# A change to a kernel

A Trainium2 kernel in raw Bass. Each change is traced through the code before it is run; then its result is given, and at the end why.

## The inputs

From the reference program:

~~~python
kernel_name = 'mk_decoder_postln_d2_seqx_r8_53abc7'
~~~

The reference program's inputs, by name, type and shape:

~~~text
x: float32 [32, 64, 256]
ctx_2048: float32 [32, 64, 256]
L0_attn_Wq: float32 [256, 256]
L0_attn_Wk: float32 [256, 256]
L0_attn_Wv: float32 [256, 256]
L0_attn_Wo: float32 [256, 256]
L0_attn_gamma: float32 [16]
L0_attn_beta: float32 [16]
L0_xattn_q_w: float32 [256, 256]
L0_xattn_q_b: float32 [256]
L0_xattn_k_w: float32 [256, 256]
L0_xattn_k_b: float32 [256]
L0_xattn_v_w: float32 [256, 256]
L0_xattn_v_b: float32 [256]
L0_xattn_k_img_w: float32 [256, 256]
L0_xattn_k_img_b: float32 [256]
L0_xattn_v_img_w: float32 [256, 256]
L0_xattn_v_img_b: float32 [256]
L0_xattn_o_w: float32 [256, 256]
L0_xattn_o_b: float32 [256]
L0_xattn_norm_q_w: float32 [256]
L0_xattn_norm_k_w: float32 [256]
L0_xattn_norm_k_img_w: float32 [256]
L0_ffn_Wg: float32 [16, 256]
L0_ffn_W1: float32 [16, 176, 256]
L0_ffn_W3: float32 [16, 176, 256]
L0_ffn_W2: float32 [16, 256, 176]
L0_ffn_Ws1: float32 [352, 256]
L0_ffn_Ws3: float32 [352, 256]
L0_ffn_Ws2: float32 [256, 352]
L1_attn_Wq: float32 [256, 256]
L1_attn_Wk: float32 [256, 64]
L1_attn_Wv: float32 [256, 64]
L1_attn_Wo: float32 [256, 256]
L1_xattn_Wq: float32 [256, 256]
L1_xattn_Wk: float32 [256, 256]
L1_xattn_Wv: float32 [256, 256]
L1_ffn_rw1: float32 [256, 128]
L1_ffn_rw2: float32 [128, 8]
L1_ffn_w1: float32 [8, 256, 1024]
L1_ffn_b1: float32 [8, 1024]
L1_ffn_w2: float32 [8, 1024, 256]
L1_ffn_b2: float32 [8, 256]
~~~

## The kernel

This version passes the check below. Parts that the changes do not touch are left out, as marked.

~~~python
import concourse.bass as bass
from concourse import mybir
from contextlib import ExitStack
import numpy as np
F32 = mybir.dt.float32
BF16 = mybir.dt.bfloat16
U32 = mybir.dt.uint32
ACT = mybir.ActivationFunctionType
ALU = mybir.AluOpType
AX = mybir.AxisListType.X
BATCH, SEQ, DIM = 32, 64, 256
TOKENS = BATCH * SEQ
P = 128
TILES = TOKENS // P
TG = 4
GROUPS = TILES // TG
GTOK = TG * P
KC = DIM // P
PER = P // SEQ
GSEQ = TG * PER
E0, I0, SHARED = 16, 176, 2
EALL = E0 + SHARED
# ... lines 23 to 28 left out
HS, SC = SHARED * I0, 3
class Steps:
    def __init__(self, sem, k=0):
        self.sem, self.k = sem, k
# ... lines 33 to 40 left out
def product(nc, dst, stills, movings):
    n = len(stills)
    for i in range(n):
        last = nc.tensor.matmul(dst, stills[i], movings[i], start=i == 0, stop=i == n - 1)
    return last
def chunks(x, t):
    return [x[:, m, t * P:(t + 1) * P] for m in range(KC)]
class Count:
    def __init__(self, es, nc, name, per=1, step=1, counted=None):
        self.per, self.step = per, step
        self.sem, self.base = (counted.sem, counted.base + counted.total) if counted else (
            es.enter_context(nc.semaphore(name)), 0)
        self.total = PAIRS * per * step
    def at(self, i, k=0):
        return self.base + (i * self.per + k + 1) * self.step
class Banks:
    def __init__(self, es, nc, name, banks, uses):
# ... lines 58 to 60 left out
        self.full = es.enter_context(nc.semaphore(name + "full"))
        self.emptied = {e: es.enter_context(nc.semaphore(name + "emptied" + e)) for e in "AD"}
        self.next = 0
    def bank(self, use):
        return self.banks[self.place[use] % len(self.banks)]
# ... lines 66 to 68 left out
    def before_fill(self, pe, use):
        i = self.place[use]
        assert i == self.next, (use, self.uses[self.next])
        self.next += 1
        if i >= len(self.banks):
            pe.wait_ge(*self.done(i - len(self.banks)))
    def wait_full(self, engine, use):
        engine.wait_ge(self.full, self.place[use] + 1)
    def wait_emptied(self, engine, use):
        engine.wait_ge(*self.done(self.place[use]))
def busy(nc, bank, block, n, blocks=4):
    dst = bank[:, 0:blocks * P].rearrange("p (c k) -> p c k", k=P)
    for _ in range(n):
        nc.tensor.matmul(dst, block, block.unsqueeze(1).broadcast_to([P, blocks, P]), start=True, stop=True)
PAIRS = TILES // 2
PTOK = 2 * P
RG = 4
# ... lines 86 to 98 left out
def layer0(nc, es, io, fx):
    PJ, SB, OB = fx.PJ, fx.SB, fx.OB
    X, XTA = fx.X, fx.XT
    ROUNDS = PAIRS + 2
    def inputs_of(g):
        return {name: [(name, g, i) for i in range(n)] for name, n in
                (("la_q", 2), ("la_k", 2), ("la_var", 1), ("la_v", 2), ("xa_k", 2), ("xa_ks", 1), ("xa_kb", 1),
                 ("xa_v", 2))}
    fill = {(i, s): [] for i in range(-1, ROUNDS) for s in range(4)}
    for g in range(GROUPS):
        n, i = inputs_of(g), 2 * (g - 1)
        if g == 0:
            fill[-1, 0] += n["la_q"] + n["la_k"] + n["la_var"] + n["la_v"]
            fill[0, 0] += n["xa_k"]
            fill[0, 1] += n["xa_ks"]
            fill[0, 2] += n["xa_kb"]
            fill[0, 3] += n["xa_v"]
        else:
            fill[i, 0] += n["la_q"]
            fill[i, 1] += n["la_k"]
            fill[i, 2] += n["la_var"]
            fill[i + 1, 0] += n["la_v"]
# ... lines 121 to 130 stand in the diff
               "xa_v": "D", "la_otr": "A", "la_out": "D", "xa_xtr": "A", "xa_q": "A", "xa_qs": "D", "xa_otr": "A",
               "xa_out": "D", "r_xtr": "A", "r_logit": "D"}
    def la(i):
        return i < PAIRS
    def xa(i):
        return 0 <= i - 1 < PAIRS
    def router(i):
        return 0 <= i - 2 < PAIRS
    uses = list(fill[-1, 0])
    for i in range(ROUNDS):
        uses += fill[i, 0]
        uses += [("r_xtr", i - 2)] * router(i)
        uses += fill[i, 1]
# ... lines 144 to 153 left out
    pj = Banks(es, nc, "l0_pj_", PJ, [(u, emptier[u[0]]) for u in uses])
    def sem(name):
        return es.enter_context(nc.semaphore("l0_" + name))
# ... lines 157 to 161 left out
    ls_full, xs_full, pt_full = count("ls_full"), count("xs_full"), count("pt_full", RG)
    ls_used, xs_used, pt_used = count("ls_used", RG), count("xs_used", RG), count("pt_used", RG)
    lw_ready, xw_ready = count("lw_ready", RG), count("xw_ready", RG)
    lo_full, lo_done, xo_full, xo_done = (count(n, 2) for n in ("lo_full", "lo_done", "xo_full", "xo_done"))
    fx.first_counts = {"pt_full": pt_full, "pt_used": pt_used, "lo_full": lo_full, "lo_done": lo_done,
                       "xo_full": xo_full, "xo_done": xo_done}
# ... lines 168 to 171 left out
    with ExitStack() as mem:
        def sb(name, shape):
            return mem.enter_context(nc.sbuf_tensor("l0_" + name, shape, F32))
        wqk, wv = sb("wqk", [P, KC, 2 * DIM]), sb("wv", [P, KC, DIM])
# ... lines 176 to 181 left out
        XTIN, CT = fx.inputs[:, 0], fx.inputs[:, 1]
        QM, KL = sb("QM", [P, 2, KC, GSEQ, 2, SEQ]), sb("KL", [P, 2, KC, GTOK])
        KX, V, V2 = (sb("KX", [P, 2, KC, GSEQ, 2, SEQ]), sb("V", [P, 2, TG, H16, 2 * 17]),
                     sb("V2", [P, 2, TG, PER, 8, 2 * 17]))
        SQ, SQK = sb("SQ", [P, 2 * KC, GTOK]), sb("SQK", [P, KC, GTOK])
        KR, RKB = sb("KR", [P, KC, GTOK]), sb("RKB", [P, GTOK])
        dq, tk, rk2 = sb("dq", [P, 2, TG, H16]), sb("tk", [P, TG, H16]), sb("rk2", [P, TG, H16])
        ks = sb("ks", [P, TG])
        W, WX, WT = sb("W", [P, RG, 4 * P]), sb("WX", [P, RG, 4 * P]), sb("WT", [P, RG, 4, P])
        O, OT, O2, OT2 = sb("O", [P, 2, DIM]), sb("OT", [P, KC, PTOK]), sb("O2", [P, 2, DIM]), sb("OT2", [P, KC, PTOK])
        XT = sb("XT", [P, KC, PTOK])
        SQQ, QX, qs = sb("SQQ", [P, KC, PTOK]), sb("QX", [P, KC, PTOK]), sb("qs", [P, 2, 2])
        mx, den = sb("mx", [P, RG, 8]), sb("den", [P, 2, H16])
# ... lines 195 to 200 stand in the diff
            @block.sync
            def _(sp):
                sp.dma_start(wnat[:, 0], io["la_wq"].rearrange("(m p) i -> p m i", p=P)).then_inc(ld_w, 16)
# ... lines 204 to 216 stand in the diff
                        "(t p) d -> p t d", p=P)).then_inc(ld_x.sem, 16)
                for i, n in enumerate(("qb", "kb", "nq", "nk")):
                    sp.dma_start(vecs[:, i], io[n]).then_inc(ld_n, 16)
                for dst, src in ((vb, io["vb"]), (ob, io["ob"])):
                    sp.dma_start(dst[:], src).then_inc(ld_n, 16)
                for dst, src in ((wv, io["la_wv"]), (wo, io["la_wo"]), (xwq, io["xa_wq"]), (xwk, io["xa_wk"]),
                                 (xwv, io["xa_wv"]), (xwo, io["xa_wo"]), (wg, io["wg"])):
                    sp.dma_start(dst[:], src.rearrange("(m p) o -> p m o", p=P)).then_inc(ld_n, 16)
                def zero(dst, done, n):
                    sp.dma_start(dst.rearrange("(n p) d -> p n d", p=P),
                                 fx.zeros[:].unsqueeze(1).broadcast_to([P, n, DIM])).then_inc(done, 16)
# ... lines 228 to 259 stand in the diff
            def _(pool):
                nc.gpsimd.memset(V[:], 0.0).then_inc(zeroed, 1)
                nc.gpsimd.memset(V2[:], 0.0).then_inc(zeroed, 1)
# ... lines 263 to 286 left out
                pool.wait_ge(fx.ready, fx.READY)
                pool.wait_ge(ld_n, NLOADS)
                pool.wait_ge(folded, 5)
                for i in range(ROUNDS):
                    if i == PAIRS - 2:
                        pj.wait_full(pool, ("xa_v", GROUPS - 1, 1))
                        nc.gpsimd.memset(fx.S13[:, :, :, HS:], 0.0)
                        nc.gpsimd.memset(fx.S2[:, SC - 1, :], 0.0).then_inc(fx.padded, 1)
                    if la(i):
                        norm_root(i, 0, ln1_stats, ln1_root)
                    for s in range(4):
                        for name, g, _ in fill[i, s]:
# ... lines 299 to 302 left out
                            elif name == "xa_kb":
# ... lines 304 to 312 left out
                    if xa(i):
                        norm_root(i - 1, 1, ln2_stats, ln2_root)
            @block.scalar
            def _(act):
                act.wait_ge(fx.ready, fx.READY)
                act.wait_ge(folded, 5)
                act.wait_ge(zeroed, 3)
                def inputs(i, s):
                    for use in fill[i, s]:
                        name, g, m = use
                        if name == "kv":
# ... lines 324 to 332 stand in the diff
                            for a in range(2):
                                last = nc.scalar.activation(
                                    QM[:, g % 2, m, :, a, :], pj.bank(use)[:].rearrange("p (s q) -> p s q", s=GSEQ),
                                    ACT.Identity, bias=cbp[:, a:a + 1], scale=par[:, a:a + 1])
                            last.then_inc(pj.emptied["A"], 1)
                        elif name == "la_k":
                            pj.wait_full(act, use)
                            nc.scalar.activation(SQ[:, KC + m, :], pj.bank(use)[:], ACT.Square, bias=cbp[:, 2:3])
                            nc.scalar.activation(KL[:, g % 2, m, :], pj.bank(use)[:], ACT.Identity,
                                                 bias=cbp[:, 2:3]).then_inc(pj.emptied["A"], 1)
                        elif name == "xa_k":
                            pj.wait_full(act, use)
                            if g:
                                act.wait_ge(kx_full.sem, kx_full.at(g - 1))
                            nc.scalar.activation(SQK[:, m, :], pj.bank(use)[:], ACT.Square, bias=cols[:, 1, m:m + 1])
                            nc.scalar.activation(KR[:, m, :], pj.bank(use)[:], ACT.Identity,
                                                 bias=cols[:, 1, m:m + 1]).then_inc(pj.emptied["A"], 1)
                        elif name == "xa_kb":
                            pj.wait_full(act, use)
                            nc.scalar.activation(RKB[:], pj.bank(use)[:], ACT.Copy).then_inc(pj.emptied["A"], 1)
                def turned_pair(use, dst):
                    pj.wait_full(act, use)
                    nc.scalar.activation(dst.rearrange("p m (t q) -> p t m q", t=2),
                                         pj.bank(use)[:].rearrange("p (t m q) -> p t m q", t=2, m=KC),
                                         ACT.Copy).then_inc(pj.emptied["A"], 1)
                def exps(j, which):
                    act.wait_ge(q_root.sem, q_root.at(j))
                    for r in which:
# ... lines 361 to 364 left out
                        last.then_inc(xw_ready.sem, 1)
                inputs(-1, 0)
                for i in range(ROUNDS):
# ... lines 368 to 373 left out
                    if router(i):
                        turned_pair(("r_xtr", i - 2), XTA[:, :, (i - 2) * PTOK:(i - 1) * PTOK])
                    if xa(i):
                        exps(j, (0, 1))
                    inputs(i, 1)
                    if la(i):
                        use = ("la_otr", i)
                        pj.wait_full(act, use)
                        nc.scalar.activation(OT[:].rearrange("p a (c q) -> p c a q", c=2 * PER),
                                             pj.bank(use)[:].rearrange("p (c a q) -> p c a q", c=2 * PER, a=2),
                                             ACT.Copy).then_inc(pj.emptied["A"], 1)
                    inputs(i, 2)
                    if xa(i):
                        exps(j, (2, 3))
                        for r in range(RG):
                            act.wait_ge(pt_full.sem, pt_full.at(j, r))
                            nc.scalar.activation(WT[:, r].rearrange("p c q -> p (c q)"), SB[r][:],
                                                 ACT.Copy).then_inc(pt_used.sem, 1)
                    inputs(i, 3)
                    if la(i):
                        turned_pair(("xa_xtr", i), XT[:])
                    if xa(i):
                        turned_pair(("xa_otr", j), OT2[:])
                    if la(i):
# ... lines 398 to 403 left out
                        last.then_inc(pj.emptied["A"], 1)
            @block.vector
            def _(dve):
                own = fx.dve_steps
                nc.vector.memset(O[:, 0, 0:P], 1.0).then_inc(idle, 1)
                dve.wait_ge(fx.ready, fx.READY)
# ... lines 410 to 429 left out
                def inputs(i, s):
                    for use in fill[i, s]:
# ... lines 432 to 436 left out
                        if name == "la_var":
                            nc.vector.tensor_scalar(dq[:, g % 2].rearrange("p t h -> p (t h)"), got[:, 0:4 * H16],
                                                    EPS_LN, 16.0 * EPS_LN * EPS_LN, ALU.mult, ALU.add)
                            nc.vector.tensor_scalar(tk[:].rearrange("p t h -> p (t h)"), got[:, 4 * H16:8 * H16],
                                                    1.0 / D16, EPS_LN, ALU.mult, ALU.add).then_inc(pj.emptied["D"], 1)
                            pj.wait_emptied(dve, use)
                            own(dve, nc.vector.reciprocal(rk2[:], tk[:]))
                        elif name == "la_v":
# ... lines 445 to 454 left out
                            last.then_inc(pj.emptied["D"], 1)
                        elif name == "xa_ks":
                            nc.vector.tensor_scalar(ks[:], got[:, 0:TG], DIM * EPS_RMS, None,
                                                    ALU.add).then_inc(pj.emptied["D"], 1)
                        else:
# ... lines 460 to 466 left out
                            last.then_inc(pj.emptied["D"], 1)
                def outputs(p, full, done, to, extra):
                    for t in range(2):
                        dve.wait_ge(full.sem, full.at(p, t))
# ... lines 471 to 480 left out
                def moments(use, p, n, stats):
                    pj.wait_full(dve, use)
                    both = X[:, pair_tiles(p), :]
                    nc.vector.tensor_tensor(both, pj.bank(use)[:].rearrange("p (t d) -> p t d", t=2), both,
                                            ALU.add).then_inc(pj.emptied["D"], 1)
# ... lines 486 to 508 left out
                for i in range(ROUNDS):
# ... lines 510 to 527 left out
                    if router(i):
                        use = ("r_logit", i - 2)
                        pj.wait_full(dve, use)
                        nc.vector.tensor_copy(fx.LG[:, pair_tiles(i - 2), :], pj.bank(use)[:, 0:2 * E0].rearrange(
                            "p (t e) -> p t e", t=2)).then_inc(pj.emptied["D"], 1)
# ... lines 533 to 545 left out
                    if la(i):
                        use = ("xa_qs", i)
                        pj.wait_full(dve, use)
                        nc.vector.tensor_scalar(qs[:, i % 2], pj.bank(use)[:, 0:2], DIM * EPS_RMS, None,
                                                ALU.add).then_inc(pj.emptied["D"], 1)
# ... lines 551 to 553 left out
            def _(pe):
                pe.wait_ge(idle, 1)
                busy(nc, PJ[0], O[:, 0, 0:P], 3)
                pe.wait_ge(fx.ready, fx.READY)
# ... lines 558 to 578 left out
                def variances(g, t):
                    bank = pj.bank(("la_var", g, 0))
                    for s in range(PER):
                        for m in range(KC):
                            for a in range(2):
                                at = t * H16 + 8 * m + s
                                tok = slice(t * P + s * SEQ, t * P + (s + 1) * SEQ)
                                nc.tensor.matmul(bank[a * SEQ:(a + 1) * SEQ, at:at + 7:2], SQ[:, m, tok],
                                                 fx.hm16[:, a:8:2], start=True, stop=True)
                    for m in range(KC):
                        at = 4 * H16 + t * H16 + 8 * m
# ... lines 590 to 617 stand in the diff
                            last = product(nc, bank[:], [xwk[:, m, n * P:(n + 1) * P] for m in range(KC)],
                                           [CT[:, m, :] for m in range(KC)])
                        elif name == "xa_ks":
                            pj.wait_emptied(pe, ("xa_k", g, 1))
                            for t in range(TG):
                                last = product(nc, bank[:, t:t + 1], chunks(SQK, t), [fx.ones[:, 0:1]] * KC)
                        elif name == "xa_kb":
                            pe.wait_ge(k_root.sem, k_root.at(g))
                            for t in range(TG):
                                last = nc.tensor.matmul(bank[:, t * P:(t + 1) * P], ks[:, t:t + 1].broadcast_to([P, P]),
                                                        fx.ident[:], start=True, stop=True)
# ... lines 629 to 638 left out
                        last.then_inc(pj.full, 1)
                def turn_pair(use, src):
# ... lines 641 to 644 left out
                    last.then_inc(pj.full, 1)
                def out_pair(use, turned, w):
# ... lines 647 to 650 left out
                    last.then_inc(pj.full, 1)
                inputs(-1, 0)
                for i in range(ROUNDS):
                    j = i - 1
                    g, gx = i // 2, j // 2
                    if la(i):
                        pj.wait_emptied(pe, ("la_k", g, 1))
                        if i >= 2:
                            pe.wait_ge(pt_used.sem, pt_used.at(i - 2, RG - 1))
# ... lines 660 to 663 left out
                    if xa(i):
                        pj.wait_emptied(pe, ("xa_q", j))
                        pe.wait_ge(kx_full.sem, kx_full.at(gx))
                        if la(i):
                            pe.wait_ge(ls_used.sem, ls_used.at(i, RG - 1))
                        else:
                            pe.wait_ge(pt_used.sem, pt_used.at(j - 1, RG - 1))
# ... lines 671 to 675 left out
                    if la(i):
                        pe.wait_ge(lw_ready.sem, lw_ready.at(i, RG - 1))
                        pj.wait_emptied(pe, ("la_v", g, 1))
# ... lines 679 to 689 left out
                    inputs(i, 1)
# ... lines 691 to 693 left out
                    if router(i):
                        use = ("r_logit", i - 2)
                        pj.before_fill(pe, use)
                        pj.wait_emptied(pe, ("r_xtr", i - 2))
                        for t in range(2):
                            last = product(nc, pj.bank(use)[:, t * E0:(t + 1) * E0], chunks(XTA, 2 * (i - 2) + t),
                                           [wg[:, m, :] for m in range(KC)])
                        last.then_inc(pj.full, 1)
# ... lines 702 to 724 stand in the diff
                        pj.wait_emptied(pe, ("xa_v", gx, 1))
                        if la(i):
                            pe.wait_ge(lo_done.sem, lo_done.at(i, 1))
                        for t in range(2):
# ... lines 729 to 741 left out
                    if la(i):
# ... lines 743 to 748 left out
                        last.then_inc(pj.full, 1)
# ... lines 750 to 752 left out
                    if la(i):
# ... lines 754 to 758 left out
                        last.then_inc(pj.full, 1)
I32 = mybir.dt.int32
class Route:
# ... lines 762 to 778 left out
        self.need, self.key, self.exp, self.rank, self.after = (sb(n, [P, 1]) for n in
                                                                ("need", "key", "exp", "rank", "after"))
        self.diag, self.less = sb("diag", [P, P]), sb("less", [P, P])
        self.vals, self.req, self.last = sb("vals", [P, 3, slot_tiles]), sb("req", [P, TILES]), sb("last", [P, 1])
        self.table = sb("table", [P, 3, slot_tiles], I32)
        self.tslot, self.texp, self.tneed = (self.table[:, i, :] for i in range(3))
        self.ready = sb("ready", [P, TILES], I32)
        sem = lambda n: es.enter_context(nc.semaphore(x + n))
# ... lines 787 to 880 left out
    def order_on_dve(self, nc, dve, slot_no, ident, tile_row, key_bank, table_bank, fill=None, fills=((), ())):
# ... lines 882 to 924 left out
    def ready_on_dve(self, nc, dve, ident, req_bank, ready_bank, ahead, fill=None, fills=((), ())):
# ... lines 926 to 949 left out
        v.tensor_copy(self.ready[:], ready_bank[:, 0:TILES]).then_inc(self.placed, 1)
    def ready_on_pe(self, nc, pe, ones, ident, req_bank, ready_bank, between=None):
        pe.wait_ge(self.steps.sem, self.req_step)
        nc.tensor.transpose(req_bank[0:TILES, 0:P], self.req[:], ident[:]).then_inc(self.counted, 1)
# ... lines 954 to 959 left out
def tile_pipeline(engine, step, n, visits=(), done=0):
    for at, visit in (*visits, (n - PEEL, None)):
# ... lines 962 to 979 left out
def add_rows(nc, pool, fx, t, own, fetch=None):
# ... lines 981 to 984 left out
        last = nc.gpsimd.tensor_scalar(rows[:, k], rows[:, k], fx.wt0[:, t, k:k + 1], 1.0, ALU.mult, ALU.mult)
# ... lines 986 to 993 left out
        self.wq, self.wk, self.wv = sb("wq", [P, KC, DIM]), sb("wk", [P, KC, DIM]), sb("wv", [P, KC, SEQ])
# ... lines 995 to 1023 left out
def moe0(nc, es, io, fx):
# ... lines 1025 to 1028 left out
    with ExitStack() as mem:
        def sb(name, shape, dt=F32):
            return mem.enter_context(nc.sbuf_tensor("m0_" + name, shape, dt))
        def sem(name):
            return es.enter_context(nc.semaphore("m0_" + name))
# ... lines 1034 to 1036 left out
        S13, S2 = fx.S13, fx.S2
# ... lines 1038 to 1043 left out
        ld_sh, ld_w, padded = fx.ld_sh, sem("ld_w"), fx.padded
# ... lines 1045 to 1055 left out
        with nc.Block() as block:
            @block.sync
            def _(sp):
                for b in range(2):
                    sp.sem_inc(stored[b], 16)
                sp.wait_ge(fx.slots_zeroed, 32)
                for m in range(KC):
                    sp.dma_start(W13[:, m], io["w13"][m, :, 0:E0, :]).then_inc(ld_w, 16)
                sp.dma_start(W2A[:], io["w2"][0:P, 0:E0, :]).then_inc(ld_w, 16)
                sp.wait_ge(padded, 2)
                sp.dma_start(W2B[0:KI], io["w2"][P:I0, 0:E0, :]).then_inc(ld_w, 16)
                sp.wait_ge(r.placed, 2)
                def load(j, b, checked=None):
                    if checked is not None:
                        need = sp.value_load(r.tneed[0:1, bass.ds(checked, 1)], min_val=1, max_val=TILES)
                    s = sp.value_load(r.tslot[0:1, bass.ds(j, 1)], min_val=0, max_val=NT - 1)
                    sp.wait_ge(t_full, j + 1)
                    if checked is not None:
                        sp.wait_ge(in_place, need)
                    sp.dma_start(XG[:, b, :].unsqueeze(1), slots[:, bass.ds(s, 1), :]).then_inc(ld_x[b], 16)
# ... lines 1076 to 1096 left out
            def _(pool):
                nc.gpsimd.memset(HT, 0.0)
                nc.gpsimd.memset(W2B[:], 0.0).then_inc(padded, 1)
# ... lines 1100 to 1106 left out
                pool.wait_ge(fx.slots_zeroed, 32)
# ... lines 1108 to 1129 left out
                def may_fetch(t):
                    pool.wait_ge(y_used, pool.value_load(r.ready[0:1, t:t + 1], min_val=3, max_val=NT + 2))
# ... lines 1132 to 1148 left out
            def _(act):
                act.wait_ge(padded, 2)
                for g in range(GROUPS):
                    for c in range(SC):
# ... lines 1153 to 1158 left out
                        nc.scalar.activation(US[:, n % 2, :], BT[1][:], ACT.Copy).then_inc(sh_used, 1)
# ... lines 1160 to 1183 left out
                def step(j, b, ahead):
                    if follows(ahead, 3):
                        rows(j + 3, b + 3)
                    if follows(ahead, 2):
                        silu(j + 2, b + 2)
                    if follows(ahead, 1):
                        turned_product(j + 1, b + 1)
                    store(j, b)
                def load(j, b):
                    need = act.value_load(r.tneed[0:1, j:j + 1], min_val=1, max_val=TILES)
                    s = act.value_load(r.tslot[0:1, j:j + 1], min_val=0, max_val=NT - 1)
                    act.wait_ge(t_full, j + 1)
                    act.wait_ge(in_place, need)
                    act.dma_start(XG[:, b, :].unsqueeze(1), slots[:, bass.ds(s, 1), :]).then_inc(ld_x[b], 16)
# ... lines 1198 to 1212 left out
            def _(dve):
# ... lines 1214 to 1232 left out
                def product(j, b):
                    dve.wait_ge(gate, j + 1)
                    nc.vector.tensor_tensor(H[:, b % 2, :], BU[b % 2][:, I0:IW], SG[:, b % 2, :],
                                            ALU.mult).then_inc(h_done, 1)
                def step(j, b, ahead):
                    if follows(ahead, 2):
                        product(j + 2, b + 2)
                    dve.wait_ge(y_full, j + 1)
                    dve.wait_ge(stored[b % 2], 8 * (j + (2 - b % 2)))
                    nc.vector.tensor_copy(Y[:, b % 2, :], BY[b % 2][:, 0:DIM]).then_inc(y_used, 1)
# ... lines 1243 to 1247 left out
            def _(pe):
# ... lines 1249 to 1299 left out
                def step(j, b, ahead):
                    if follows(ahead, 3):
                        rows(j + 3, (b + 3) % 4)
                    if follows(ahead, 2):
                        gate_up(j + 2, b + 2)
                    if follows(ahead, 1):
                        turn_product(j + 1, b + 1)
                    e = expert(j)
                    if not follows(ahead, 2):
                        pe.wait_ge(y_used, j - 1)
                    pe.wait_ge(ht_used, j + 1)
                    nc.tensor.matmul(BY[b % 2][:, 0:DIM], HT[:, b % 2, 0, :], W2A[:, bass.ds(e, 1), :],
                                     start=True, stop=False)
                    nc.tensor.matmul(BY[b % 2][:, 0:DIM], HT[:, b % 2, 1, :], W2B[:, bass.ds(e, 1), :],
                                     start=False, stop=True).then_inc(y_full, 1)
# ... lines 1315 to 1328 left out
def layer1(nc, es, io, fx):
    PJ, SB, OB, X = fx.PJ, fx.SB, fx.OB, fx.X
    ROUNDS = range(-1, PAIRS + 2)
# ... lines 1332 to 1349 left out
    pj = Banks(es, nc, "l1_pj_", PJ, [(u, "D" if u[0] in ("sa_out", "xb_out", "xb_q", "r1_logit") else "A") for u in uses])
    def sem(name):
        return es.enter_context(nc.semaphore("l1_" + name))
# ... lines 1353 to 1359 left out
    pt_full, pt_used, lo_full, lo_done, xo_full, xo_done = (
        count(n, fx.first_counts[n].per, counted=fx.first_counts[n]) for n in (
            "pt_full", "pt_used", "lo_full", "lo_done", "xo_full", "xo_done"))
# ... lines 1363 to 1370 left out
    with ExitStack() as mem:
        def sb(name, shape, dt=F32):
            return mem.enter_context(nc.sbuf_tensor("l1_" + name, shape, dt))
        first = fx.l1
        wq, wk, wv, wo, xwq = first.wq, first.wk, first.wv, first.wo, first.xwq
# ... lines 1376 to 1378 left out
        XT = sb("XT", [P, KC, PTOK])
        QS, KMS = sb("QS", [P, KC, PTOK]), sb("KMS", [P, KC, 2 * PER, 2, SEQ])
        VS, VX = sb("VS", [P, 2, 2, PER, 8, 2 * 17]), sb("VX", [P, 2, 2, H32, 2 * 9])
        W, WT = sb("W", [P, RG, 4 * P]), sb("WT", [P, RG, 4, P])
        WX = sb("WX", [P, 2, RG, KC, 4, SEQ])
        O2, O, OT = sb("O2", [P, 2, DIM]), fx.GA[:, 1, 0:2], fx.GA[:, 1, 2:4]
        OT2 = sb("OT2", [P, 2, 2, PER, SEQ])
        SQ, SQK = sb("SQ", [P, 2, DIM]), sb("SQK", [P, 2, DIM])
# ... lines 1387 to 1392 left out
        def xtr(p):
            lo = max(p - 1, 0) * PTOK
# ... lines 1395 to 1397 left out
        with nc.Block() as block:
            @block.sync
            def _(sp):
                def keys_and_values(p):
                    for n in range(2):
                        sp.dma_start(KV[:, p % 2, n], fx.kv[p * PTOK:(p + 1) * PTOK, n * DIM:(n + 1) * DIM].rearrange(
                            "(t p) d -> p t d", p=P)).then_inc(fx.ld_kc[p % 2], 16)
# ... lines 1405 to 1413 left out
            def _(pool):
# ... lines 1415 to 1462 left out
            def _(act):
# ... lines 1464 to 1576 left out
            def _(dve):
# ... lines 1578 to 1681 left out
            def _(pe):
# ... lines 1683 to 1865 left out
def moe1(nc, es, io, fx):
    NS, CH = fx.NS1, I1 // P
    E2 = 2 * E1
    HC, WB, CHECKED = CH // 2, 4, 12
    AHEAD, LAG, POOL_WRITES = 2, 2, PAIRS - 2
    with ExitStack() as mem:
        def sb(name, shape):
            return mem.enter_context(nc.sbuf_tensor("m1_" + name, shape, F32))
        def sem(name):
            return es.enter_context(nc.semaphore("m1_" + name))
        X = fx.X
# ... lines 1877 to 1879 left out
        w1, w2 = sb("w1", [P, WB, KC, I1]), fx.w2
# ... lines 1881 to 1906 left out
        with nc.Block() as block:
            @block.sync
            def _(sp):
# ... lines 1910 to 1917 left out
                def load(j, b, checked):
                    if checked:
                        need = sp.value_load(r.tneed[0:1, bass.ds(j, 1)], min_val=1, max_val=TILES)
                    s = slot(j)
                    sp.wait_ge(t_full, j + 1)
                    if checked:
                        sp.wait_ge(in_place, need)
                    sp.dma_start(XG[:, b, :].unsqueeze(1), slots[:, bass.ds(s, 1), :]).then_inc(ld_x[b], 16)
# ... lines 1926 to 1933 left out
                def step(j, b, ahead, checked=False):
                    if follows(ahead, 6):
                        load(j + 6, (b + 2) % 4, checked)
                    if follows(ahead, WB):
                        load_w1(j + WB, b, 2 * j + 4)
                    s = slot(j)
                    sp.wait_ge(stored[(b + 1) % 2], 8 * j + (16 if b % 2 == 0 else 24))
                    sp.sem_inc(finished, 1)
                    sp.wait_ge(y_used, j + 1)
                    sp.dma_start(rows_out[:, bass.ds(s, 1), :], Y[:, b % 2, :].unsqueeze(1)).then_inc(stored[b % 2], 16)
# ... lines 1944 to 1958 left out
            def _(pool):
# ... lines 1960 to 2002 left out
            def _(act):
# ... lines 2004 to 2017 left out
                def step(j, b, ahead):
                    if follows(ahead, 2):
                        rows(j + 2, b)
                    if follows(ahead, 1):
                        gelu(j + 1, b + 1)
                    act.wait_ge(y_full, j + 1)
                    act.wait_ge(stored[b % 2], 8 * (j + (2 - b % 2)))
                    nc.scalar.activation(Y[:, b % 2, :], BY[b % 2][:, 0:DIM], ACT.Copy).then_inc(y_used, 1)
                def load(j):
                    need = act.value_load(r.tneed[0:1, j:j + 1], min_val=1, max_val=TILES)
                    s = act.value_load(r.tslot[0:1, j:j + 1], min_val=0, max_val=NS - 1)
                    act.wait_ge(in_place, need)
                    act.dma_start(XG[:, j, :].unsqueeze(1), slots[:, bass.ds(s, 1), :]).then_inc(ld_x[j], 16)
# ... lines 2031 to 2047 left out
            def _(dve):
# ... lines 2049 to 2120 left out
            def _(pe):
# ... lines 2122 to 2162 left out
                def up(j, b):
                    pe.wait_ge(t_used, j + 1)
                    pe.wait_ge(ld_w1[b], 8 * (j - b) + 32)
                    for i in range(2):
                        pe.wait_ge(h_gelu, 2 * j + i + 1)
                        for c in range(HC):
                            for m in range(KC):
                                lo = (i * HC + c) * P
# ... lines 2171 to 2174 left out
                def step(j, b, ahead):
                    if follows(ahead, 2):
                        rows(j + 2, (b + 2) % 4)
                    if follows(ahead, 1):
                        up(j + 1, (b + 1) % 4)
                    e = expert(j)
                    for i in range(2):
                        pe.wait_ge(h_gelu, 2 * j + i + 3)
                        for c in range(i * HC, (i + 1) * HC):
                            last = nc.tensor.matmul(BY[b % 2][:, 0:DIM], HT[:, b % 2, c, :],
                                                    w2[:, bass.ds(e, 1), c, :], start=c == 0, stop=c == CH - 1)
                    last.then_inc(y_full, 1)
# ... lines 2187 to 2200 left out
def decoder(nc, io):
    es = ExitStack()
    with es:
        fx = Fixed()
        def sb(name, shape):
            return es.enter_context(nc.sbuf_tensor(name, shape, F32))
        banks = [es.enter_context(nc.psum_tensor(f"bank{i}", [P, 512], F32)) for i in range(8)]
        fx.PJ, fx.SB, fx.OB = banks[0:2], banks[2:6], banks[6:8]
        fx.ident, fx.ones = sb("ident", [P, P]), sb("ones", [P, P])
        fx.cmask = sb("cmask", [P, SEQ])
        fx.cneg = sb("cneg", [P, SEQ])
        fx.hm16 = sb("hm16", [P, 8])
        fx.hm8 = sb("hm8", [P, 16])
        fx.neghalf, fx.epsln, fx.epsrms = sb("neghalf", [P, 1]), sb("epsln", [P, 1]), sb("epsrms", [P, 1])
        fx.NS0 = (TOKENS * TOP0 + E0 * (P - 1)) // P
        fx.NS1 = (TOKENS * TOP1 + E1 * (P - 1)) // P
        rows = fx.NS0 * P
        fx.xs, fx.ys = (nc.dram_tensor(n, (rows, DIM), F32).ap() for n in ("xs", "ys"))
        fx.xs1, fx.ys1 = (nc.dram_tensor(n, (rows, DIM), F32).ap() for n, rows in
                          (("xs1", fx.NS1 * P), ("ys1", fx.NS1 * P)))
        fx.kv = nc.dram_tensor("kv", (TOKENS, 2 * DIM), F32).ap()
        fx.kv_kept, fx.ld_kc = ([es.enter_context(nc.semaphore(f"{n}{b}")) for b in range(2)] for n in ("kv_kept", "ld_kc"))
        fx.tri = sb("tri", [P, NGRP, NGRP])
        fx.last_first = sb("last_first", [P, E0])
        fx.before = sb("before", [P, P])
        fx.thresholds = sb("thresholds", [P, TILES])
        fx.tile_row = sb("tile_row", list(io["tile_row"].shape))
        fx.slot_no = sb("slot_no", [P, 2])
        fx.dve_steps, fx.pool_steps = (Steps(es.enter_context(nc.semaphore(n))) for n in ("dve_steps", "pool_steps"))
        fx.slots_zeroed = es.enter_context(nc.semaphore("slots_zeroed"))
        fx.slots_zeroed1 = es.enter_context(nc.semaphore("slots_zeroed1"))
        fx.LG1 = sb("LG1", [P, TILES, E1])
        early = es.enter_context(ExitStack())
        fx.zeros, fx.LG = (early.enter_context(nc.sbuf_tensor(n, shape, F32, side="right")) for n, shape in (
            ("zeros", [P, DIM]), ("LG", [P, TILES, E0])))
        fx.inputs, fx.S2 = (early.enter_context(nc.sbuf_tensor(n, shape, F32, side="right")) for n, shape in (
            ("inputs", [P, 2, KC, GTOK]), ("S2", [P, SC, DIM])))
        fx.S13 = fx.inputs[:].rearrange("p a m t -> p (a m t)")[:, 0:KC * 2 * SC * P].rearrange(
            "p (m i h) -> p m i h", m=KC, i=2)
        fx.HT = fx.inputs[:].rearrange("p a m t -> p (a m t)")[:, KC * 2 * SC * P:].rearrange(
            "p (b c t) -> p b c t", b=2, c=2)
        fx.padded, fx.ld_sh = (es.enter_context(nc.semaphore(n)) for n in ("padded", "ld_sh"))
        (fx.pos0, fx.wt0), (fx.pos1, fx.wt1) = (
            (es.enter_context(nc.sbuf_tensor(n + "pos", [P, TILES, k], U32)), sb(n + "wt", [P, TILES, k]))
            for n, k in (("r0_", TOP0), ("r1_", TOP1)))
        fx.ready = es.enter_context(nc.semaphore("constants"))
        fx.READY = 15 * 16
        with nc.Block() as block:
            @block.scalar
            def _(act):
# ... lines 2251 to 2256 left out
        fx.X, fx.GA = sb("X", [P, TILES, DIM]), sb("GA", [P, 2, TOP0, DIM])
        with ExitStack() as turned:
            fx.XT = turned.enter_context(nc.sbuf_tensor("XT", [P, KC, TOKENS], F32))
# ... lines 2260 to 2263 left out
            fx.w2 = es.enter_context(nc.sbuf_tensor("w2", [P, E1, I1 // P, DIM], F32, side="right"))
# ... lines 2265 to 2267 left out
def layouts(a):
# ... lines 2269 to 2299 left out
    kv = np.concatenate([a["L1_xattn_Wk"], a["L1_xattn_Wv"]])
# ... lines 2301 to 2304 left out
    w13 = np.concatenate(both, 1)
    ar["w13"] = w13.transpose(2, 0, 1).reshape(KC, P, EALL, 2 * I0)
    w2 = np.concatenate([a["L0_ffn_W2"], a["L0_ffn_Ws2"].reshape(DIM, SHARED, I0).transpose(1, 0, 2)])
# ... lines 2308 to 2321 left out
    io = {}
    for name, v in arrays.items():
        io[name] = nc.dram_tensor("in_" + name, v.shape, mybir.dt.from_np(v.dtype), kind="ExternalInput").ap()
# ... lines 2325 to 2328 left out
~~~

## The check

Each version is built for the chip and then run in the instruction-level simulator with its race detector on. The run must end, and the outputs must be finite and agree with the reference within bounds. A version can fail by a data race, a semaphore race, a deadlock, NaN or inf, wrong values, a read of memory that it has not written, or a refusal by the build. The simulator fills memory that was never written with NaN and refuses most reads of bytes that still belong to an earlier tile.

## Change 1, to the kernel above

~~~diff
--- before.py
+++ after.py
@@ -121,10 +121,15 @@
             fill[i + 1, 1] += n["xa_k"]
             fill[i + 1, 2] += n["xa_ks"]
             fill[i + 1, 3] += n["xa_kb"] + n["xa_v"]
-    kv_tiles = iter(range(TILES))
-    for i, counts in ((PAIRS - 2, (1, 1, 1, 1)), (PAIRS - 1, (1, 2, 1, 1)), (PAIRS, (2, 1, 1, 1)), (PAIRS + 1, (2, 0, 0, 0))):
+    kv_tiles = iter(("kv", t, 0) for t in range(TILES))
+    among = {0: ("la_v", 0, 0)}
+    for g in range(1, GROUPS):
+        front, among[g] = next(kv_tiles), next(kv_tiles)
+        fill[2 * (g - 1), 2] = [front] + fill[2 * (g - 1), 2] + [among[g]]
+    KV_EARLY = 2 * (GROUPS - 1)
+    for i, counts in ((PAIRS - 2, (2, 1, 1, 1)), (PAIRS - 1, (2, 1, 1, 1)), (PAIRS, (0, 0, 0, 0))):
         for s, n in enumerate(counts):
-            fill[i, s] += [("kv", next(kv_tiles), 0) for _ in range(n)]
+            fill[i, s] += [next(kv_tiles) for _ in range(n)]
     def context_at(p):
         return 16 * (p // 2 + 1 + (p % 2 == 0))
     emptier = {"kv": "A", "la_q": "A", "la_k": "A", "la_var": "D", "la_v": "D", "xa_k": "A", "xa_ks": "D", "xa_kb": "A",
@@ -195,6 +200,8 @@
         st, mv, rs = sb("st", [P, 2, 2, 6]), sb("mv", [P, 2, 2, 2]), sb("rs", [P, 2, 2])
         kvw = fx.GA[:, 0].rearrange("p k d -> p (k d)").rearrange("p (m o) -> p m o", m=KC)
         KC_T = fx.GA[:, 1].rearrange("p k d -> p (k d)").rearrange("p (b m t) -> p b m t", b=2, m=KC)
+        def kv_staged(t):
+            return (XTA[:, t % 2, TOKENS - GTOK:] if t < KV_EARLY else SQK[:, t % 2, :])
         wnat = SQ[:].rearrange("p (n m) o -> p n m o", n=2)[:, :, :, 0:DIM]
         vecs = KR[:].rearrange("p m (v d) -> p (m v) d", d=DIM)
         with nc.Block() as block:
@@ -204,13 +211,10 @@
                 sp.dma_start(wnat[:, 1], io["la_wk"].rearrange("(m p) i -> p m i", p=P)).then_inc(ld_w, 16)
                 sp.dma_start(centre[:], io["centre"]).then_inc(ld_w, 16)
                 sp.dma_start(gb[:], io["gb"]).then_inc(ld_w, 16)
-                def load(g):
-                    if g:
-                        pj.wait_full(sp, ("la_v", g - 1, 1))
+                def load_channels(g):
                     sp.dma_start(XTIN, io["xT"][:, g * GTOK:(g + 1) * GTOK].rearrange(
                         "(m p) t -> p m t", p=P)).then_inc(ld_xt.sem, 16)
-                    if g:
-                        pj.wait_full(sp, ("xa_v", g - 1, 1))
+                def load_context(g):
                     sp.dma_start(CT, io["cT"][:, g * GTOK:(g + 1) * GTOK].rearrange(
                         "(m p) t -> p m t", p=P)).then_inc(ld_c.sem, 16)
                     sp.dma_start(X[:, g * TG:(g + 1) * TG, :], io["x"][g * GTOK:(g + 1) * GTOK, :].rearrange(
@@ -228,32 +232,44 @@
                 def context(p):
                     sp.dma_start(KC_T[:, p % 2], io["cT"][:, p * PTOK:(p + 1) * PTOK].rearrange(
                         "(m p) t -> p m t", p=P)).then_inc(fx.ld_kc[p % 2], 16)
-                load(0)
-                load(1)
-                sp.wait_ge(fx.ready, fx.READY)
-                zero(fx.xs, fx.slots_zeroed, fx.NS0)
-                load(2)
-                zero(fx.ys, fx.slots_zeroed, fx.NS0)
-                load(3)
-                zero(fx.xs1, fx.slots_zeroed1, fx.NS1)
-                zero(fx.ys1, fx.slots_zeroed1, fx.NS1)
+                def shared_weights():
+                    sp.wait_ge(fx.padded, 1)
+                    for m in range(KC):
+                        for i in range(2):
+                            sp.dma_start(fx.S13[:, m, i, 0:HS].rearrange("p (e h) -> p e h", e=SHARED),
+                                         io["w13"][m, :, E0:EALL, i * I0:(i + 1) * I0]).then_inc(fx.ld_sh, 16)
+                    for c, lo, n, e, at in ((0, 0, P, 0, 0), (1, 0, I0 - P, 0, P), (1, I0 - P, 2 * P - I0, 1, 0),
+                                            (2, 0, HS - 2 * P, 1, 2 * P - I0)):
+                        sp.dma_start(fx.S2[lo:lo + n, c, :], io["w2"][at:at + n, E0 + e, :]).then_inc(fx.ld_sh, 16)
+                load_channels(0)
+                load_context(0)
                 sp.dma_start(kvw, io["xb_wkv"].rearrange("(m p) o -> p m o", p=P)).then_inc(fx.ld_kc[0], 16)
                 context(0)
                 context(1)
-                pj.wait_full(sp, ("xa_v", GROUPS - 1, 1))
-                sp.wait_ge(fx.padded, 1)
-                for m in range(KC):
-                    for i in range(2):
-                        sp.dma_start(fx.S13[:, m, i, 0:HS].rearrange("p (e h) -> p e h", e=SHARED),
-                                     io["w13"][m, :, E0:EALL, i * I0:(i + 1) * I0]).then_inc(fx.ld_sh, 16)
-                for c, lo, n, e, at in ((0, 0, P, 0, 0), (1, 0, I0 - P, 0, P), (1, I0 - P, 2 * P - I0, 1, 0),
-                                        (2, 0, HS - 2 * P, 1, 2 * P - I0)):
-                    sp.dma_start(fx.S2[lo:lo + n, c, :], io["w2"][at:at + n, E0 + e, :]).then_inc(fx.ld_sh, 16)
-                for t in range(TILES):
-                    pj.wait_emptied(sp, ("kv", t, 0))
-                    sp.dma_start(fx.kv[t * P:(t + 1) * P, :], SQK[:, t % 2, :]).then_inc(fx.kv_kept[t % 2], 16)
-                    if t % 2 and t // 2 + 2 < PAIRS:
-                        context(t // 2 + 2)
+                for name, g, n in [use for i in range(-1, ROUNDS) for s in range(4) for use in fill[i, s]]:
+                    use = name, g, n
+                    if name == "kv":
+                        pj.wait_emptied(sp, use)
+                        sp.dma_start(fx.kv[g * P:(g + 1) * P, :], kv_staged(g)).then_inc(fx.kv_kept[g % 2], 16)
+                        if g % 2 and g // 2 + 2 < PAIRS:
+                            context(g // 2 + 2)
+                    elif use == ("la_v", g, 1) and g + 1 < GROUPS:
+                        pj.wait_full(sp, use)
+                        load_channels(g + 1)
+                    elif use == ("xa_v", g, 1):
+                        pj.wait_full(sp, use)
+                        if g + 1 < GROUPS:
+                            load_context(g + 1)
+                            if g == 0:
+                                sp.wait_ge(fx.ready, fx.READY)
+                                zero(fx.xs, fx.slots_zeroed, fx.NS0)
+                            elif g == 1:
+                                zero(fx.ys, fx.slots_zeroed, fx.NS0)
+                            else:
+                                zero(fx.xs1, fx.slots_zeroed1, fx.NS1)
+                                zero(fx.ys1, fx.slots_zeroed1, fx.NS1)
+                        else:
+                            shared_weights()
                 for b in range(2):
                     sp.wait_ge(fx.kv_kept[b], 16 * TILES // 2)
             @block.gpsimd
@@ -324,9 +340,9 @@
                             pj.wait_full(act, use)
                             if g >= 2:
                                 act.wait_ge(fx.kv_kept[g % 2], 16 * (g // 2))
-                            else:
+                            if g == KV_EARLY:
                                 pj.wait_full(act, ("xa_ks", GROUPS - 1, 0))
-                            nc.scalar.activation(SQK[:, g % 2, :], pj.bank(use)[:], ACT.Copy).then_inc(pj.emptied["A"], 1)
+                            nc.scalar.activation(kv_staged(g), pj.bank(use)[:], ACT.Copy).then_inc(pj.emptied["A"], 1)
                         elif name == "la_q":
                             pj.wait_full(act, use)
                             nc.scalar.activation(SQ[:, m, :], pj.bank(use)[:], ACT.Square, bias=cbp[:, 2:3])
@@ -590,28 +606,46 @@
                         last = nc.tensor.matmul(bank[:, at:at + 8], SQ[:, KC + m, t * P:(t + 1) * P],
                                                 fx.hm16[:], start=True, stop=True)
                     return last
+                def keys_and_values(use):
+                    t = use[1]
+                    pe.wait_ge(fx.ld_kc[t // 2 % 2], context_at(t // 2))
+                    return product(nc, pj.bank(use)[:], chunks(KC_T[:, t // 2 % 2], t % 2), [kvw[:, m, :] for m in range(KC)])
+                def values(use):
+                    _, g, n = use
+                    for t in range(2):
+                        last = product(nc, pj.bank(use)[:, t * DIM:(t + 1) * DIM], chunks(XTIN, 2 * n + t),
+                                       [wv[:, m, :] for m in range(KC)])
+                    return last
+                def variance_steps(g, step):
+                    pj.wait_emptied(pe, ("la_k", g, 1))
+                    pj.before_fill(pe, ("la_var", g, 0))
+                    for t in range(TG):
+                        step(t)
+                        last = variances(g, t)
+                        if t == 1:
+                            pj.before_fill(pe, among[g])
+                            (values if g == 0 else keys_and_values)(among[g])
+                    last.then_inc(pj.full, 2)
                 def inputs(i, s):
                     for use in fill[i, s]:
                         name, g, n = use
+                        if use in among.values():
+                            continue
+                        if name == "la_var":
+                            variance_steps(g, lambda t: None)
+                            continue
                         pj.before_fill(pe, use)
                         bank = pj.bank(use)
                         if name == "kv":
-                            pe.wait_ge(fx.ld_kc[g // 2 % 2], context_at(g // 2))
-                            last = product(nc, bank[:], chunks(KC_T[:, g // 2 % 2], g % 2), [kvw[:, m, :] for m in range(KC)])
+                            last = keys_and_values(use)
                         elif name in ("la_q", "la_k"):
                             if use == ("la_q", g, 0):
                                 pe.wait_ge(ld_xt.sem, ld_xt.at(g))
                             at = (DIM if name == "la_k" else 0) + n * P
                             last = product(nc, bank[:], [wqk[:, m, at:at + P] for m in range(KC)],
                                            [XTIN[:, m, :] for m in range(KC)])
-                        elif name == "la_var":
-                            pj.wait_emptied(pe, ("la_k", g, 1))
-                            for t in range(TG):
-                                last = variances(g, t)
                         elif name == "la_v":
-                            for t in range(2):
-                                last = product(nc, bank[:, t * DIM:(t + 1) * DIM], chunks(XTIN, 2 * n + t),
-                                               [wv[:, m, :] for m in range(KC)])
+                            last = values(use)
                         elif name == "xa_k":
                             if n == 0:
                                 pe.wait_ge(ld_c.sem, ld_c.at(g))
@@ -702,23 +736,23 @@
                     if la(i):
                         pj.wait_emptied(pe, ("la_otr", i))
                         out_pair(("la_out", i), OT, wo)
-                    beside = xa(i) and [u for u in fill[i, 2] if u[0] == "la_var"]
+                    def turn_weights(r):
+                        pe.wait_ge(xw_ready.sem, xw_ready.at(j, r))
+                        for c in range(4):
+                            last = nc.tensor.transpose(SB[r][:, c * P:(c + 1) * P], WX[:, r, c * P:(c + 1) * P],
+                                                       fx.ident[:])
+                        last.then_inc(pt_full.sem, 1)
+                    beside = xa(i) and any(u[0] == "la_var" for u in fill[i, 2])
                     if beside:
-                        pj.before_fill(pe, beside[0])
-                        pj.wait_emptied(pe, ("la_k", beside[0][1], 1))
+                        front, (_, g_next, _), _ = fill[i, 2]
+                        pj.before_fill(pe, front)
+                        keys_and_values(front).then_inc(pj.full, 1)
+                        variance_steps(g_next, turn_weights)
                     else:
                         inputs(i, 2)
-                    if xa(i):
-                        for r in range(RG):
-                            pe.wait_ge(xw_ready.sem, xw_ready.at(j, r))
-                            for c in range(4):
-                                last = nc.tensor.transpose(SB[r][:, c * P:(c + 1) * P], WX[:, r, c * P:(c + 1) * P],
-                                                           fx.ident[:])
-                            last.then_inc(pt_full.sem, 1)
-                            if beside:
-                                last = variances(beside[0][1], r)
-                    if beside:
-                        last.then_inc(pj.full, 1)
+                        if xa(i):
+                            for r in range(RG):
+                                turn_weights(r)
                     inputs(i, 3)
                     if xa(i):
                         pe.wait_ge(pt_used.sem, pt_used.at(j, RG - 1))
~~~

### Trace

1. Hunks, in order.
 - Fill tables: TILES = 16, PAIRS = 8, ROUNDS = 10, GROUPS = 4, KV_EARLY = 6. Six "kv" uses move to `fill[0,2]`, `fill[2,2]`, `fill[4,2]`; ten stay in rounds 6 and 7. `among` names one PJ use per group.
 - `kv_staged(t)`: tiles 0..5 stage in `XTA[:, t % 2, 1536:]`, the rest in SQK.
 - Sync: `load` is split; loads, zeroing, kv stores and shared weights follow fill order. Semaphores it raises there: `ld_xt`, `ld_c`, `ld_x`, `ld_kc`, `kv_kept`, `slots_zeroed`, `slots_zeroed1`, `ld_sh`.
 - Scalar: the kv copy goes to `kv_staged(g)`, and the SQK wait applies only at g = 6.
 - Tensor `inputs`: helper functions, and `variance_steps`, which fills two PJ banks and ends with `.then_inc(pj.full, 2)`.
 - Tensor round body: `turn_weights(r)`, a front kv, and variances interleaved with the turns.

2. Fill tables by hand. The group loop leaves `fill[0,2] = [xa_kb 0, la_var 1]`, which becomes `[kv0, xa_kb 0, la_var 1, kv1]`. `fill[2,2]` is `[kv2, la_var 2, kv3]` and `fill[4,2]` is `[kv4, la_var 3, kv5]`. The xa_ks uses of later groups go to rounds 1, 3 and 5, so they do not enter these lists. The remaining counts are (2,1,1,1) twice, ten tiles, so 6 + 10 = 16 and the iterator is used up exactly. The three-way unpacking `front, (_, g_next, _), _ = fill[i, 2]` meets three entries at i = 2 and i = 4. At i = 0, `xa(0)` is false, so the plain path runs.

3. Staging. `XTA[:, t % 2, TOKENS - GTOK:]` is [128, 512], the size of a bank `[P, 512]`. Does the router overwrite it too early? `turned_pair` writes columns (i-2)*256 onward, so it reaches column 1536 at pair 6, in round 8. Tiles 4 and 5 are staged in round 4, and tiles 6 and 7 (round 6) wait `kv_kept[g % 2]` at 16*3 = 48, which covers the stores of tiles 4 and 5. The Trainium skill's DMA page says the full increment means the data has landed, so those stores have finished reading before round 8.

4. Early kv inputs. kv0 waits `ld_kc[0]` at `context_at(0)` = 16*(0+1+1) = 32: the kvw load plus context 0, both now issued right after `load_context(0)`. kv2 belongs to pair 1 and waits `ld_kc[1]` at 16, from `context(1)`. kv4 belongs to pair 2 and waits `ld_kc[0]` at 48; `context(2)` is issued after the store for g = 3. These values are reachable provided kv3 is emptied.

5. First use of `variance_steps`, g = 0 in round -1. `among[0]` is `("la_v", 0, 0)`, which directly follows la_var 0 in the list, so the `i == self.next` assertion holds for la_var, then la_v. The la_v before_fill waits for the use two places earlier, la_k(0,1), already waited on. The final increment of 2 publishes both banks; the matmuls complete in program order, so both are filled by then. Vector consumes la_var, then la_v, and nothing in `lambda t: None` waits. No cycle arises.

6. Round 0, g = 1. Tensor fills kv0 and xa_kb 0 with one increment each. `variance_steps(1, lambda)` fills la_var 1 and, after t = 1, kv1. The kv1 before_fill waits for xa_kb 0 to be emptied. Scalar's `inputs(0, 2)` takes kv0, then xa_kb 0, then waits for kv1, so xa_kb 0 is emptied first. Tensor ends with the increment of 2 and Scalar passes.

7. Round 2, the first `beside` round: i = 2, j = 1. Tensor fills kv2 and increments `full`, then calls `variance_steps(2, turn_weights)`:
 - t = 0: `turn_weights(0)` waits `xw_ready.at(1, 0)` = (4+0+1) = 5.
 - t = 1: it waits 6, then does variances, before_fill for kv3 (needs kv2 emptied by Scalar) and the kv3 matmuls, with no increment.
 - t = 2: `turn_weights(2)` waits `xw_ready.at(1, 2)` = 7.
 - t = 3: it waits 8.
 - Only then `last.then_inc(pj.full, 2)`.

8. Who raises `xw_ready` to 7? The `last.then_inc(xw_ready.sem, 1)` line is in Scalar's `exps`, once per r. Round 1 gives 4 (j = 0). In round 2, `exps(j, (0, 1))` gives 6. The 7th comes from `exps(j, (2, 3))`, which Scalar's body places after `inputs(i, 2)`.

9. Can Scalar get through `inputs(2, 2)`? Its loop is `for use in fill[i, s]`, with no skip of `among`, which is tested only in Tensor's `inputs`. It copies kv2, takes no action for la_var 2 (emptied by "D"), then at kv3 runs `pj.wait_full(act, use)`, that is `full >= place + 1`. If la_var 2 has place p, kv3 has place p+1 and the wait asks for p+2. After the kv2 increment `full` stands at p. The only thing that raises it to p+2 is the increment of 2 after `variances(2, 3)`.

10. Closing the loop: Scalar waits at kv3 for `full` = p+2. Tensor gives that only after `turn_weights(2)` and `turn_weights(3)`, which need `xw_ready` 7 and 8. Scalar gives those only after leaving `inputs(2, 2)`. Each engine issues its own stream in order, so neither can pass. Before the change only la_var sat in this interleave, and Vector emptied it, so Scalar reached `exps(j, (2, 3))` freely.

11. Could an unseen line break the cycle? Scalar's sequence from `inputs(i, 1)` through `inputs(i, 2)` to `exps(j, (2, 3))` is printed without a gap. So are Tensor's `variance_steps` and the `beside` branch. The omitted lines inside `exps` precede its increment and cannot move the call. Vector's la_var 2 wait asks for p+1, also unmet, so it stalls too and supplies nothing.

12. Remaining places. Sync waits for kv3 to be emptied in round 2 and therefore stops there as well. `shared_weights` still waits `padded` and comes after `pj.wait_full(sp, ("xa_v", 3, 1))`. The SQK guard at g = 6 waits for the full mark of xa_ks of group 3, and tile 7 follows on the same Scalar queue.

13. Weighing: the stop in round 2 does not depend on timing, since the `full` and `xw_ready` waits form a cycle on every schedule. The staging and load paths traced show no earlier fault. The forecast is a deadlock between Scalar and Tensor, with the other engines waiting behind them.

Verdict before the run: it deadlocks (chance of passing: 4 in 100).

### Result

The version deadlocked.

~~~text
DeadlockException: Deadlock detected!
simulate(): machine quiescent with 55 timeline(s) still parked — deadlock:
  core 0 I-1022: parked on SemWait { wait: SyncWait { sync_type: semaphore, id: 111, ant_name: Some("l0_pj_full"), wait_mode: sem_ge_imm, wait_value: Some(50), wait_reg: None }, receive_overhead_ns: 7 }
  core 0 I-126: parked on SemWait { wait: SyncWait { sync_type: semaphore, id: 112, ant_name: Some("l0_pj_emptiedA"), wait_mode: sem_ge_imm, wait_value: Some(31), wait_reg: None }, receive_overhead_ns: 0 }
  core 0 I-2219: parked on SemWait { wait: SyncWait { sync_type: semaphore, id: 130, ant_name: Some("l0_xw_ready"), wait_mode: sem_ge_imm, wait_value: Some(7), wait_reg: None }, receive_overhead_ns: 29 }
[cut]
~~~

## Trying a fix

Steps 7 to 10 found it. In round 2, `l0_pj_full` 50 is Vector's la_var wait, `l0_xw_ready` 7 is Tensor's `turn_weights(2)`, and `l0_pj_emptiedA` 31 is likely Sync's kv3 wait. Scalar's own wait, 51, falls in the cut part. Scalar must supply 7 before kv3.

~~~diff
--- before.py
+++ after.py
@@ -399,7 +399,8 @@
                                              pj.bank(use)[:].rearrange("p (c a q) -> p c a q", c=2 * PER, a=2),
                                              ACT.Copy).then_inc(pj.emptied["A"], 1)
+                    if xa(i):
+                        exps(j, (2, 3))
                     inputs(i, 2)
                     if xa(i):
-                        exps(j, (2, 3))
                         for r in range(RG):
                             act.wait_ge(pt_full.sem, pt_full.at(j, r))
~~~

Scalar now raises `xw_ready` to 8 before it waits for kv2 or kv3, so all four turns proceed and the increment of 2 arrives. Rounds 2 and 4 are both covered, and no count changes. The scores that `exps` reads are likely filled without needing Scalar's `inputs(i, 2)`. The remaining risks are an unprinted wait inside `exps`, and a later fault in rounds 4 to 9 that the deadlock hid. Chance of passing: 80 in 100.

The patched version passed the check.

The patched version passed (it was not run on a chip), so the cycle is gone. The patch cures it but orders more than needed: in every `xa(i)` round Scalar's `inputs(i, 2)`, kv2 included, now follows `exps(j, (2, 3))`. Deferring kv3 and kv5 alone would also do. "Vector's la_var wait" and "Scalar's own wait, 51" rest on a use order partly left out.

## Why change 1 failed

The rule comes from the code: a wait cycle between engines that each run their own stream in order holds on every schedule. Before the change, la_var was the one PJ use filled among the turns, and Vector emptied it, so no wait of Scalar ahead of `exps(j, (2, 3))` needed the turns of rows 2 and 3. The Trainium skill's hang page lists unsatisfiable dependencies or semaphore waits as a cause of hangs, so a chip would hang too (not run).

The trace in hindsight. The forecast was right, and by the true cause. Steps 7 to 10 decided it.

Step 4 is false in "`context(2)` is issued after the store for g = 3" and in "provided kv3 is emptied": `context(g // 2 + 2)` with g = 1 gives `context(2)`, and g = 3 gives `context(3)`. So kv4's load depends on kv1 being emptied. Step 1's "ten stay in rounds 6 and 7" is also wrong in "stay": the old table spread the kv uses over rounds 6 to 9, with nine in rounds 6 and 7. Nothing in the forecast rests on either.

The result bears out step 8 and fits, in step 12, the stop of Sync. How `exps` is written rests partly on left-out lines; the message agrees with the reading of them. The pass of the patched version agrees with step 13, where the staging and load paths showed no earlier fault.

To carry over. When the semaphore increment that publishes one or more banks comes only after interleaved work, check every consumer of those banks: if its engine must still supply something to that interleaved work, its wait must come after the supply in that engine's order.
